# A change to a kernel

A Trainium2 kernel in Tile for eight cores. Each change is traced through the code before it is run; then its result is given, and at the end why.

## The inputs

From the reference program:

~~~python
kernel_name = 'mk_macaron_d1_jaxref_r4_939477'
_drawn_inputs = setup_float32
def setup_float32(seed: int=0):
    np.random.seed(seed)
    _w = jnp.asarray
    def _L0_attn_setup():
        import jax, jax.numpy as jnp
        import numpy as np
        B, N, D, H = (2, 512, 256, 8)
        DH = D // H
        key = jax.random.key(0)
        k0, k1, k2 = jax.random.split(key, 3)
        s = 1.0 / np.sqrt(D).astype(np.float32)
        return {'x': jax.random.normal(k0, (B, N, D), dtype=jnp.float32), 'w_qkv': jax.random.normal(k1, (3 * D, D), dtype=jnp.float32) * s, 'b_qkv': jnp.zeros((3 * D,), dtype=jnp.float32), 'w_o': jax.random.normal(k2, (D, D), dtype=jnp.float32) * s, 'b_o': jnp.zeros((D,), dtype=jnp.float32)}
    _L0_attn_in = _L0_attn_setup()
    def _L0_ffn_setup():
        import jax, jax.numpy as jnp
        import numpy as np
        from functools import partial
        HEADS = 16
        EPS = 1e-12
        def _l2_normalize(z):
            n = jnp.linalg.norm(z, axis=-1, keepdims=True)
            return z / jnp.maximum(n, EPS)
        key = jax.random.key(0)
        kx, kq, kk, kv, ko, kf = jax.random.split(key, 6)
        B, S, D, L = (2, 512, 256, 256)
        scale = 0.02
        return {'x': jax.random.normal(kx, (B, S, D), dtype=jnp.float32), 'Wq': jax.random.normal(kq, (D, L), dtype=jnp.float32) * scale, 'Wk': jax.random.normal(kk, (D, L), dtype=jnp.float32) * scale, 'Wv': jax.random.normal(kv, (D, L), dtype=jnp.float32) * scale, 'Wo': jax.random.normal(ko, (L, D), dtype=jnp.float32) * scale, 'Wff': jax.random.normal(kf, (D, D), dtype=jnp.float32) * scale}
    _L0_ffn_in = _L0_ffn_setup()
    _d = {'L0_attn_x': _L0_attn_in['x'], 'L0_attn_w_qkv': _L0_attn_in['w_qkv'], 'L0_attn_b_qkv': _L0_attn_in['b_qkv'], 'L0_attn_w_o': _L0_attn_in['w_o'], 'L0_attn_b_o': _L0_attn_in['b_o'], 'L0_ffn_Wq': _L0_ffn_in['Wq'], 'L0_ffn_Wk': _L0_ffn_in['Wk'], 'L0_ffn_Wv': _L0_ffn_in['Wv'], 'L0_ffn_Wo': _L0_ffn_in['Wo'], 'L0_ffn_Wff': _L0_ffn_in['Wff']}
    _x0 = _d['L0_attn_x']
    _d['L0_attn_x'] = jax.random.normal(jax.random.fold_in(jax.random.key(0), 1), (8, 1024, 256), dtype=_x0.dtype)
    del _x0
    return _d
def setup_float32(seed=0):
    import zlib
    import numpy as np
    out = dict(_drawn_inputs(seed))
    spreads = {'L0_attn_b_qkv': (0.0, 0.1), 'L0_attn_b_o': (0.0, 0.8)}
    factors = {'L0_ffn_Wq': 8.0, 'L0_ffn_Wk': 8.0}
    for name, (base, spread) in spreads.items():
        noise = np.random.default_rng([zlib.crc32(name.encode()), seed]).standard_normal(out[name].shape)
        drawn = base * np.exp(spread * noise) if base else spread * noise
        out[name] = jnp.asarray(drawn.astype(out[name].dtype))
    for name, factor in factors.items():
        out[name] = (out[name] * factor).astype(out[name].dtype)
    return out
def setup_inputs():
    return {k: jnp.asarray(v).astype(jnp.bfloat16) for k, v in setup_float32(0).items()}
~~~

## The kernel

This version passes the check below. Parts that the changes do not touch are left out, as marked.

~~~python
import random
from contextlib import ExitStack, contextmanager
import concourse.bass as bass
from concourse import mybir
from concourse.libnrt import PhysicalAddress
from concourse.replica_groups import get_dma_mask_from_physical, logical_to_physical_core_id
from concourse.masks import make_identity
BF = mybir.dt.bfloat16
F32 = mybir.dt.float32
I32 = mybir.dt.int32
AF = mybir.ActivationFunctionType
ALU = mybir.AluOpType
AX = mybir.AxisListType
ET = mybir.EngineType
NT = 8
D = 256
H = 16
DH = 16
LN_EPS = 1e-5
L2_EPS2 = 1e-24
S60 = float(2**60)
S26 = float(2**26)
SAFE = (60.0 * 16.0) ** 2
LAG = 11
PAD = 44
class Plan:
    def __init__(self, banks):
        self.ops, self.writers, self.users, self.banks, self.rings = [], {}, {}, banks, {}
        self.early = {}
        self.at = {}
    def op(self, engs, fn, reads=(), writes=(), alloc=None):
        o = dict(engs=engs, fn=fn, deps=[], alloc=alloc, n=len(self.ops), at=max([self.at.get(k, 0.0) for k in reads], default=0.0))
        for k in reads:
            o["deps"] += [w for w in self.writers.get(k, []) if w not in o["deps"]]
        for k in writes:
            self.writers.setdefault(k, []).append(o["n"])
        for k in (*reads, *writes):
            self.users.setdefault(k, []).append(o["n"])
        if alloc:
            self.rings.setdefault(alloc[1], []).append(alloc[0])
        self.ops.append(o)
    def schedule(self, free, window, rng):
        ops, n = self.ops, len(self.ops)
        tailc = [0.0] * n
        for o in reversed(ops):
            tailc[o["n"]] += min(o["engs"].values()) * (1.0 + (rng.random() if rng else 0.0))
            for d in o["deps"]:
                tailc[d] = max(tailc[d], tailc[o["n"]] + 0.15)
        t = dict.fromkeys([e for o in ops for e in o["engs"]], 0.0)
        t.update(free)
        end, where, ring, out = {}, {}, {}, []
        waits = [len(o["deps"]) for o in ops]
        after = [[] for _ in ops]
        for o in ops:
            for d in o["deps"]:
                after[d].append(o["n"])
        open_ = [i for i in range(n) if not waits[i]]
        while open_:
            best = {}
            for i in open_:
                o = ops[i]
                ready = o["at"]
                if o["alloc"]:
                    key, tag = o["alloc"]
                    r = ring.get(tag, 0)
                    if key != self.rings[tag][r]:
                        continue
                    if r >= self.banks[tag]:
                        us = self.users[self.rings[tag][r - self.banks[tag]]]
                        if any(u not in end for u in us):
                            continue
                        ready = max(ready, max(end[u] for u in us) + 0.15)
                cand = None
                for e, c in o["engs"].items():
                    st = max(t[e], ready)
                    for d in o["deps"]:
                        if where[d] == e:
                            lat = 0.0 if e == "P" else 0.13
                        else:
                            lat = 0.2 if where[d] == "P" else 0.17
                        st = max(st, end[d] + lat)
                    if cand is None or st + c < cand[0] + cand[2]:
                        cand = (st, e, c)
                best.setdefault(cand[1], []).append((cand[0], -tailc[i], i, cand[2]))
            pick = None
            for e, cs in best.items():
                lo = min(c[0] for c in cs)
                c = min((c for c in cs if c[0] <= lo + window), key=lambda c: (c[1], c[0]))
                if pick is None or c[0] < pick[0]:
                    pick = (c[0], e, c[2], c[3])
            st, e, i, c = pick
            open_.remove(i)
            end[i], where[i] = st + c, e
            t[e] = st + c
            if ops[i]["alloc"]:
                ring[ops[i]["alloc"][1]] = ring.get(ops[i]["alloc"][1], 0) + 1
            out.append((st, len(out), i, e))
            for j in after[i]:
                waits[j] -= 1
                if not waits[j]:
                    open_.append(j)
        assert len(out) == n
        cost = max(end.values()) + sum(w * end[i] for i, w in self.early.items())
        return cost, sorted(out)
    def issue(self, free=None, tries=150):
        rng = random.Random(1)
        found = [self.schedule(free or {}, w, None) for w in (0.05, 0.1, 0.14, 0.2, 0.3)]
        found += [self.schedule(free or {}, rng.choice((0.05, 0.1, 0.14, 0.2, 0.3)), rng) for _ in range(tries)]
        for _, _, i, e in min(found, key=lambda f: f[0])[1]:
            self.ops[i]["fn"](e)
def input_shard_spec():
    return {"L0_attn_x": (("core_a", "core_b", "hbm"), None, None)}
def kernel(tc, ins, outs):
    nc = tc.nc
# ... lines 115 to 121 left out
    ):
        pools = {}
        x0 = bp.tile([128, NT, D], BF, name="x0")
# ... lines 125 to 129 left out
        def load_w(name, eng):
            t = cp.tile([128, 2, D], BF, name=name)
            eng.dma_start(out=t[:], in_=ins[name].rearrange("(c p) l -> p c l", p=128))
            return t
# ... lines 134 to 138 left out
        wqkv = cp.tile([128, 6, D], BF, name="wqkv")
        nc.sync.dma_start(out=wqkv[:], in_=ins["L0_attn_w_qkv"].rearrange("(c p) l -> p c l", p=128))
        w_o = load_w("L0_attn_w_o", nc.sync)
        brow = cp.tile([128, 768], BF, name="brow")
        borow = cp.tile([128, 2, D], BF, name="borow")
        neghalf = cp.tile([128, NT], F32, name="neghalf")
        nc.gpsimd.memset(neghalf[:], -0.5)
        ident = cp.tile([128, 128], BF, name="ident")
        make_identity(nc, ident[:])
        warm = cp.tile([128, 512], BF, name="warm")
# ... lines 149 to 154 left out
        msk16 = cp.tile([128, 8], F32, name="msk16")
        msk32 = cp.tile([128, 4], F32, name="msk32")
        def head_masks(e):
            nc.vector.tensor_reduce(msk16[:], ident[:].rearrange("p (h e) -> p h e", e=16), AX.X, ALU.add)
            nc.vector.tensor_reduce(msk32[:], ident[:].rearrange("p (h e) -> p h e", e=32), AX.X, ALU.add)
        tiny = cp.tile([128, 1], F32, name="tiny")
        nc.vector.memset(tiny[:], 0.0)
        tout = cp.tile([128, 1], F32, name="tout")
        gsel = cp.tile([128, 2, H], BF, name="gsel")
        ones16 = cp.tile([16, 1], F32, name="ones16")
        erow = cp.tile([128, 128], BF, name="erow")
        mask = cp.tile([128, 2, 4, 32], BF, name="mask")
        xa = bp.tile([128, NT, 264], BF, name="xa")
        urow = cp.tile([128, D], BF, name="urow")
        def late_consts():
            nc.gpsimd.memset(gsel[:], 0.0)
            for g in range(2):
                nc.gpsimd.tensor_copy(gsel[:, g, 8 * g : 8 * g + 8], msk16[:])
            nc.gpsimd.memset(ones16[:], 1.0)
            nc.gpsimd.memset(erow[:], 0.0)
            nc.gpsimd.memset(erow[0:1, :], 1.0)
            for c in range(2):
                nc.gpsimd.tensor_copy(mask[:, c], msk32[:].unsqueeze(2).to_broadcast([128, 4, 32]))
            nc.gpsimd.memset(xa[:, :, D : D + 1], 1.0)
            nc.gpsimd.memset(urow[:], 0.0)
        def S_tile():
            return pools["S"].tile([128, 2, 512], F32, name="S")
        def M_tile(dt=F32, n=512):
            return pools["M"].tile([128, n], dt, name="M")
        @contextmanager
        def bank_pools(**banks):
            with ExitStack() as stack:
                for tag, n in banks.items():
                    pools[tag] = stack.enter_context(tc.psum_pool(name=f"banks_{tag}", bufs=n))
                yield Phase(banks)
        def bank(tag, dt=F32):
            return pools[tag].tile([128, 512], dt, name=tag)
        @contextmanager
        def attention_pools():
            with tc.psum_pool(name="sps", bufs=3) as a, tc.psum_pool(name="aps", bufs=1) as b, tc.psum_pool(name="mps", bufs=1) as c:
                pools.update(S=a, A=b, M=c)
                yield
        def cpy(eng, dst, src):
            if eng is nc.scalar:
                nc.scalar.activation(dst, src, AF.Copy)
            else:
                eng.tensor_copy(dst, src)
        def table(func):
            nc.scalar.activation(tout[:], tiny[:], func)
        table(AF.Exp)
        wT = cp.tile([128, 2, 3, D], BF, name="wT")
        woT = cp.tile([128, 2, D], BF, name="woT")
        wcat = cp.tile([128, 2, 512], BF, name="wcat")
        woTT = cp.tile([128, 2, D], BF, name="woTT")
        bP = cp.tile([128, 3, D], BF, name="bP")
        nbk = cp.tile([128, D], BF, name="nbk")
        bkB = cp.tile([128, D], F32, name="bkB")
        bqf = cp.tile([128, 2], F32, name="bqf")
        def prep_wt(dc):
            ps = M_tile(BF, 1024)
            for ic in range(6):
                nc.tensor.transpose(ps[:, ic * 128 : (ic + 1) * 128], wqkv[:, ic, dc * 128 : (dc + 1) * 128], ident[:])
            for s in range(3):
                nc.vector.tensor_copy(
                    wT[:, dc, s, :].rearrange("p (h e) -> p h e", e=32), ps[:, s * 256 : s * 256 + 256].rearrange("p (e h) -> p h e", h=8)
                )
        def prep_wo():
            ps = M_tile(BF, 1024)
            for jc in range(2):
                for oc in range(2):
                    nc.tensor.transpose(ps[:, (jc * 2 + oc) * 128 : (jc * 2 + oc + 1) * 128], w_o[:, oc, jc * 128 : (jc + 1) * 128], ident[:])
            for mc in range(2):
                for lc in range(2):
                    i = 4 + mc * 2 + lc
                    nc.tensor.transpose(ps[:, i * 128 : (i + 1) * 128], wo[:, lc, mc * 128 : (mc + 1) * 128], ident[:])
            nc.vector.tensor_copy(woT[:].rearrange("p c n -> p (c n)"), ps[:, 0:512])
            nc.vector.tensor_copy(woTT[:].rearrange("p c n -> p (c n)"), ps[:, 512:1024])
        def prep_wcat():
            ps = M_tile()
            for lc in range(2):
                for mc in range(2):
                    nc.tensor.matmul(ps[:, lc * 256 : lc * 256 + 256], woTT[:, mc, lc * 128 : (lc + 1) * 128], wff[:, mc, :], start=mc == 0, stop=mc == 1)
            nc.vector.tensor_scalar(wcat[:, :, 0:D], ps[:].rearrange("p (c n) -> p c n", c=2), S26, None, ALU.mult)
            nc.gpsimd.tensor_copy(wcat[:, :, D:512], wo[:])
        def prep_bias():
            for s in range(3):
                nc.gpsimd.tensor_copy(bP[:, s, :].rearrange("p (h e) -> p h e", e=32), brow[:, s * 256 : s * 256 + 256].rearrange("p (e h) -> p h e", h=8))
            nc.gpsimd.tensor_scalar(nbk[:], bP[:, 1, :], 1024.0, None, ALU.mult)
        def prep_bias2():
            ps = M_tile()
            nc.tensor.matmul(ps[:, 0:256], erow[:], bP[:, 1, :], start=True, stop=True)
            for c in range(2):
                nc.tensor.matmul(ps[:, 256 + c : 257 + c], bP[:, 0, c * 128 : c * 128 + 128], erow[:, 0:1], start=True, stop=True)
            nc.vector.tensor_copy(bkB[:], ps[:, 0:256])
            nc.vector.tensor_copy(bqf[:], ps[:, 256:258])
        def rsqrt(dst, src, n):
            nc.gpsimd.tensor_tensor(dst, src, neghalf[:, 0:n], ALU.pow)
        xnT = bp.tile([128, 2, 1024], BF, name="xnT")
        qP = bp.tile([128, 2, 1024], BF, name="qP")
        kP = bp.tile([128, 2, 1024], BF, name="kP")
        kTz = bp.tile([128, H, 1024], BF, name="kTz")
        v = bp.tile([128, NT, H, DH], BF, name="v")
        z = bp.tile([128, NT, H, DH], BF, name="z")
        zT = bp.tile([128, 2, 1024], BF, name="zT")
        sq = bp.tile([128, 2, 2, 1024], BF, name="sq")
        def hsl(half):
            return slice(half * 512, half * 512 + 512)
        def proj(ps, w, g, half):
            for dc in range(2):
                nc.tensor.matmul(ps, w[:, dc, g * 128 : (g + 1) * 128], xnT[:, dc, hsl(half)], start=dc == 0, stop=dc == 1)
        def k_mask(h, eng, cols=slice(0, 1024)):
            if eng is nc.gpsimd:
                nc.gpsimd.tensor_scalar(kTz[:, h, cols], kP[:, h // 8, cols], msk16[:, h % 8 : h % 8 + 1], 0.0, ALU.mult, ALU.add)
            else:
                nc.vector.tensor_scalar(kTz[:, h, cols], kP[:, h // 8, cols], msk16[:, h % 8 : h % 8 + 1], None, ALU.mult)
        def v_blocks(t0):
            ps = M_tile()
            for i in range(2):
                for dc in range(2):
                    nc.tensor.matmul(ps[:, i * 256 : (i + 1) * 256], xnT[:, dc, (t0 + i) * 128 : (t0 + i + 1) * 128], wv[:, dc, :], start=dc == 0, stop=dc == 1)
            nc.vector.tensor_copy(v[:, t0 : t0 + 2].rearrange("p t h d -> p t (h d)"), ps[:].rearrange("p (t n) -> p t n", t=2))
        def proj1(w, dst, half, g=1):
            ps = M_tile()
            proj(ps[:], w, g, half)
            nc.vector.tensor_copy(dst[:, g, hsl(half)], ps[:])
        def proj0(w, dst, half):
            proj1(w, dst, half, 0)
        def attention(flag, hooks):
            mx = wp.tile([16, 2, 2], F32, name="mx")
            def squares(g):
                for j, src in enumerate((qP, kP)):
                    nc.gpsimd.tensor_tensor(sq[:, j, g, :], src[:, g, :], src[:, g, :], ALU.mult)
            def head_max(j, half):
                ps = M_tile()
                for g in range(2):
                    nc.tensor.matmul(ps[0:16, :], gsel[:, g, :], sq[:, j, g, hsl(half)], start=g == 0, stop=g == 1)
                nc.vector.tensor_reduce(mx[:, j, half : half + 1], ps[0:16, :], AX.X, ALU.max)
            def flag_set():
                mm = wp.tile([16, 2], F32, name="mm")
                nc.vector.tensor_tensor(mm[:], mx[:, :, 0], mx[:, :, 1], ALU.max)
                ok = wp.tile([16, 1], F32, name="ok")
                nc.vector.tensor_tensor(ok[:], mm[:, 0:1], mm[:, 1:2], ALU.mult)
                nc.vector.tensor_scalar(ok[:], ok[:], SAFE, None, ALU.is_le)
                return ok
            def flag_out():
                ps = M_tile()
                nc.tensor.matmul(ps[0:1, 0:1], oks[0][:], ones16[:], start=True, stop=True)
                nc.vector.tensor_copy(flag[:], ps[0:1, 0:1])
            def zT_early():
                ps = M_tile(BF, 1024)
                zf = z[:].rearrange("p t h d -> p t (h d)")
                for t in range(NT):
                    nc.tensor.transpose(ps[:, t * 128 : (t + 1) * 128], zf[:, t, 0:128], ident[:])
                nc.vector.tensor_copy(zT[:, 0, :], ps[:])
            oks = []
            todo = {
# ... lines 311 to 318 left out
                28: [lambda: proj1(wq, qP, 0)],
                33: [lambda: proj1(wq, qP, 1), lambda: [k_mask(h, nc.gpsimd) for h in range(8, 16)]],
                36: [lambda: squares(0)],
                40: [lambda: squares(1)],
# ... lines 323 to 329 left out
            }
            for k_, f in hooks.items():
                todo.setdefault(k_, []).append(f)
            tiles = [(g, kb, h) for g in range(4) for kb in range(8) for h in range(4)]
            acc, Ps, vss, dens = {}, {}, {}, {}
            def av(j):
                g, kb, h = tiles[j]
                if kb == 0 and h == 0:
                    acc[0] = pools["A"].tile([128, NT, 4, DH], F32, name="acc")
                a = acc[0]
                P, vs = Ps.pop(j), vss[j // 4]
                for qb in range(NT):
                    nc.tensor.matmul(
                        a[:, qb, h, :], P[:, qb * 128 : (qb + 1) * 128], vs[:, h, :], start=kb == 0 and h == 0 and qb == 0, stop=kb == 7, skip_group_check=True
                    )
                if kb == 7 and h == 3:
                    nc.vector.tensor_copy(z[:, :, 4 * g : 4 * g + 4, :], a[:])
            n = len(tiles)
            done = 0
            def sums(i):
                g, kb, h = tiles[i]
                last = i >= n - 4
                (den, rd), vs = dens[i // 4], vss[i // 4]
                P = Ps[i]
                if i < n - 3:
                    junk = wp.tile([128, 512], BF, name="junk")
                    nc.vector.tensor_tensor_reduce(junk[:], P[:, 0:512], P[:, 512:1024], 1.0, 0.0, ALU.add, ALU.add, den[:, h : h + 1])
                hs = slice(h, h + 1) if last else slice(0, 4)
                if last or h == 3:
                    nc.vector.reciprocal(rd[:, hs, 0], den[:, hs])
                    hn = hs.stop - hs.start
                    nc.vector.tensor_tensor(
                        vs[:, hs, :], v[:, kb, 4 * g + hs.start : 4 * g + hs.stop, :], rd[:, hs, :].to_broadcast([128, hn, DH]), ALU.mult
                    )
            for i in range(n):
                g, kb, h = tiles[i]
                hd = 4 * g + h
                S = S_tile()
                for half in range(2):
                    nc.tensor.matmul(S[:, half, :], kTz[:, hd, kb * 128 : (kb + 1) * 128], qP[:, hd // 8, hsl(half)], start=True, stop=True)
                P = ppool.tile([128, 1024], BF, name="P")
                Ps[i] = P
                if h == 0:
                    dens[i // 4] = (wp.tile([128, 4], F32, name="den"), wp.tile([128, 4, 1], F32, name="rd"))
                    vss[i // 4] = wp.tile([128, 4, DH], BF, name="vs", bufs=5)
                nc.scalar.activation(
                    P[:], S[:].rearrange("p a b -> p (a b)"), AF.Exp, scale=1.0 / 16.0, accum_out=dens[i // 4][0][:, h : h + 1] if i >= n - 3 else None
                )
                lag = LAG if i < n - 24 else max(8, LAG - (i - (n - 24)) // 3)
                if i == n - 1:
                    lag = 4
                while done <= i - lag:
                    av(done)
                    done += 1
                for f in todo.get(i, []):
                    f()
                if i >= 3:
                    sums(i - 3)
            fv = nc.values_load(flag[0:1, 0:1], min_val=0, max_val=16)
            with tc.If(fv != 16, preferred_fallthrough_block=False):
                redo([Ps[j] for j in range(done, n)], [vss[j] for j in range(done // 4, n // 4)], dens[n // 4 - 1][0], acc[0])
            table(AF.Gelu)
            for i in range(n - 3, n):
                sums(i)
            for j in range(done, n):
                av(j)
        def redo(pending_P, pending_vs, pending_den, acc3):
            with tc.For_i(0, 2) as g2:
                with tc.For_i(0, 8) as hh:
                    h = g2 * 8 + hh
                    acc = M_tile()[:, 0 : NT * DH].rearrange("p (t d) -> p t d", d=DH)
                    for kb in range(8):
                        S = S_tile()
                        for half in range(2):
                            nc.tensor.matmul(
                                S[:, half, :],
                                kTz[:].rearrange("p h n -> p (h n)")[:, bass.ds(h * 1024 + kb * 128, 128)],
                                qP[:].rearrange("p g n -> p (g n)")[:, bass.ds(g2 * 1024 + half * 512, 512)],
                                start=True,
                                stop=True,
                            )
                        Sf = S[:].rearrange("p a b -> p (a b)")
                        nm = wp.tile([128, 1], F32, name="nm")
                        nc.vector.tensor_reduce(nm[:], Sf, AX.X, ALU.max, negate=True)
                        nc.vector.tensor_scalar(nm[:], nm[:], 1.0 / 16.0, None, ALU.mult)
                        P = sq[:, kb % 2, (kb // 2) % 2, :]
                        den = wp.tile([128, 1], F32, name="dn")
                        nc.scalar.activation(P, Sf, AF.Exp, bias=nm[:], scale=1.0 / 16.0, accum_out=den[:])
                        rd = wp.tile([128, 1], F32, name="rd1")
                        nc.vector.reciprocal(rd[:], den[:])
                        vs = wp.tile([128, DH], BF, name="vs1")
                        nc.vector.tensor_scalar(vs[:], v[:].rearrange("p t h d -> p (t h d)")[:, bass.ds(h * DH + kb * D, DH)], rd[:], None, ALU.mult)
                        for qb in range(NT):
                            nc.tensor.matmul(
                                acc[:, qb, :], P[:, qb * 128 : (qb + 1) * 128], vs[:], start=kb == 0 and qb == 0, stop=kb == 7, skip_group_check=True
                            )
                    zc = wp.tile([128, NT, DH], BF, name="zc")
                    nc.vector.tensor_copy(zc[:], acc)
                    zv = z[:].rearrange("p t h d -> p t (h d)")
                    nc.vector.tensor_copy(zv[:, :, bass.ds(h * DH, DH)], zc[:])
            zf = z[:].rearrange("p t h d -> p t (h d)")
            ps = M_tile(BF, 1024)
            for t in range(NT):
                nc.tensor.transpose(ps[:, t * 128 : (t + 1) * 128], zf[:, t, 0:128], ident[:])
            nc.vector.tensor_copy(zT[:, 0, :], ps[:])
            for P in pending_P:
                nc.vector.memset(P[:].bitcast(I32), 0)
            for vs in pending_vs:
                nc.vector.memset(vs[:], 0.0)
            nc.vector.memset(pending_den[:], 1.0)
            nc.vector.tensor_copy(acc3[:], z[:, :, 12:16, :])
        E = dict(A=nc.scalar, V=nc.vector, G=nc.gpsimd)
        junk_as = [cp.tile([128, D], BF, name=f"junk_a{i}") for i in range(2)]
        uniq = [0, 0]
        def junk_a():
            uniq[1] += 1
            return junk_as[uniq[1] % 2][:]
        def T(shape, dt=F32):
            uniq[0] += 1
            return bp.tile(shape, dt, name=f"w{uniq[0]}")
        class Phase(Plan):
            def __init__(self, banks):
                super().__init__(banks)
                self.b = {}
            def take(self, key, tag, dt=F32):
                if key not in self.b:
                    self.b[key] = bank(tag, dt)
                return self.b[key]
            def pe(self, cost, fn, key, tag, reads, dt=F32, first=True):
                def go(e):
                    fn(self.take(key, tag, dt))
                self.op({"P": cost}, go, reads, [key], (key, tag) if first else None)
            def warm_up(self, tag, n, reads):
                first = "W" not in self.b and "W" not in self.users
                self.pe(n / 1200, lambda ps: nc.tensor.matmul(ps[:, 0:n], warm[:, 0:128], warm[:, 0:n], start=True, stop=True), "W", tag, reads, first=first)
            def ln_stats(self, xt, j, name, style, sums=None):
                src = [f"{name}{2 * j}", f"{name}{2 * j + 1}"]
                nm, rs, ve = T([128, 2]), T([128, 2]), T([128, 2])
                if style == "V":
                    mv, sts = T([128, 2, 2]), [T([128, 6]), T([128, 6])]
                    for i in range(2):
                        self.op({"V": 0.335}, lambda e, i=i: nc.vector.bn_stats(sts[i][:], xt[:, 2 * j + i, :]), [src[i]], [f"{name}st{2 * j + i}"])
                        self.op({"V": 0.075}, lambda e, i=i: nc.vector.bn_aggr(mv[:, i, :], sts[i][:]), [f"{name}st{2 * j + i}"], [f"{name}mv{j}"])
                    self.op({"V": 0.07}, lambda e: nc.vector.tensor_scalar(ve[:], mv[:, :, 1], LN_EPS, None, ALU.add), [f"{name}mv{j}"], [f"{name}ve{j}"])
                    self.op({"V": 0.07}, lambda e: nc.vector.tensor_scalar(nm[:], mv[:, :, 0], -1.0, None, ALU.mult), [f"{name}mv{j}"], [f"{name}nm{j}"])
                else:
                    ss = T([128, 2])
                    if sums is None:
                        sums = T([128, NT])
                        for i in range(2):
                            self.op(
                                {"A": 0.36},
                                lambda e, i=i: nc.scalar.activation(junk_a(), xt[:, 2 * j + i, :], AF.Copy, accum_out=sums[:, 2 * j + i : 2 * j + i + 1]),
                                [src[i]],
                                [f"{name}su{j}"],
                            )
                    self.op(
                        {"V": 0.07},
                        lambda e: nc.vector.tensor_scalar(nm[:], sums[:, 2 * j : 2 * j + 2], -1.0 / 256, None, ALU.mult),
                        [*src, f"{name}su{j}"],
                        [f"{name}nm{j}"],
                    )
                    for i in range(2):
                        self.op(
                            {"A": 0.493},
                            lambda e, i=i: nc.scalar.activation(
                                junk_a(), xt[:, 2 * j + i, :], AF.Square, bias=nm[:, i : i + 1], accum_out=ss[:, i : i + 1]
                            ),
                            [src[i], f"{name}nm{j}"],
                            [f"{name}ss{j}"],
                        )
                    self.op(
                        {"V": 0.07}, lambda e: nc.vector.tensor_scalar(ve[:], ss[:], 1.0 / 256, LN_EPS, ALU.mult, ALU.add), [f"{name}ss{j}"], [f"{name}ve{j}"]
                    )
                self.op({"G": 0.664}, lambda e: rsqrt(rs[:], ve[:], 2), [f"{name}ve{j}", f"{name}rs{j - 1}"], [f"{name}rs{j}"])
                return nm, rs
            def ln_scale(self, xt, j, name, st, dst, out, costs):
                nm, rs = st
                nb = T([128, 2])
                for i in range(2):
                    t = 2 * j + i
                    def go(e, i=i, t=t):
                        if e == "V":
                            nc.vector.tensor_scalar(dst(t), xt[:, t, :], nm[:, i : i + 1], rs[:, i : i + 1], ALU.add, ALU.mult)
                        elif e == "G":
                            nc.gpsimd.tensor_tensor(nb[:, i : i + 1], nm[:, i : i + 1], rs[:, i : i + 1], ALU.mult)
                            nc.gpsimd.tensor_scalar(dst(t), xt[:, t, :], rs[:, i : i + 1], nb[:, i : i + 1], ALU.mult, ALU.add)
                        else:
                            nc.gpsimd.tensor_tensor(nb[:, i : i + 1], nm[:, i : i + 1], rs[:, i : i + 1], ALU.mult)
                            nc.scalar.activation(dst(t), xt[:, t, :], AF.Identity, bias=nb[:, i : i + 1], scale=rs[:, i : i + 1])
                    self.op(costs, go, [f"{name}{t}", f"{name}nm{j}", f"{name}rs{j}"], [f"{out}{t}"])
            def transposes(self, key, src, out, t):
                for dc in range(2):
                    k = f"{key}{t // 4}{dc}"
                    def go(ps, dc=dc):
                        o = (t % 4) * 128
                        nc.tensor.transpose(ps[:, o : o + 128], src(t)[:, dc * 128 : (dc + 1) * 128], ident[:])
                    self.pe(0.11, go, k, "T", [f"{out}{t}"], BF, first=k not in self.users)
            def T_evac(self, key, dst, out, half):
                for dc in range(2):
                    k = f"{key}{half}{dc}"
                    self.op({"V": 0.331, "A": 0.478}, lambda e, dc=dc, k=k: cpy(E[e], dst[:, dc, hsl(half)], self.b[k][:]), [k], [f"{out}{half}"])
            def enter(self):
                for t in range(NT):
                    self.transposes("tpn", xn_of, "xn", t)
                    if t % 4 == 3:
                        half = t // 4
                        self.T_evac("tpn", xnT, "xnT", half)
                        for w, dst, nm in ((wk, kP, "k"), (wq, qP, "q")):
                            if nm == "k" and half:
                                continue
                            key = f"p{nm}{half}"
                            self.pe(0.5, lambda ps, w=w, half=half: proj(ps[:], w, 0, half), key, "B", [f"xnT{half}", "W"])
                            self.op(
                                {"A": 0.48, "V": 0.6},
                                lambda e, key=key, dst=dst, half=half: cpy(E[e], dst[:, 0, hsl(half)], self.b[key][:]),
                                [key],
                                [f"{nm}P{half}"],
                            )
                for h in range(4):
                    self.op({"V": 0.263}, lambda e, h=h: k_mask(h, E[e], hsl(0)), ["kP0", "msk"], [f"km{h}"])
            def ffn(self, xt, xo, name, sums=None):
                zf = z[:].rearrange("p t h d -> p t (h d)")
                self.at["z"] = 0.8
                for half in range(2):
                    def tz(ps, half=half):
                        for i in range(4):
                            nc.tensor.transpose(ps[:, i * 128 : (i + 1) * 128], zf[:, 4 * half + i, 128:256], ident[:])
                    self.pe(0.43, tz, f"tz{half}", "T", ["z"], BF)
                    self.op(
                        {"A": 0.478, "V": 0.331},
                        lambda e, half=half: cpy(E[e], zT[:, 1, hsl(half)], self.b[f"tz{half}"][:]),
                        [f"tz{half}"],
                        [f"zT{half}"],
                    )
                for j in range(4):
                    kz, ky = f"z{name}{j}", f"y{name}{j}"
                    def mm(ps, c, o, j=j):
                        for i in range(2):
                            t = 2 * j + i
                            nc.tensor.matmul(
                                ps[:, i * 256 : (i + 1) * 256],
                                zT[:, c, t * 128 : (t + 1) * 128],
                                wcat[:, c, o : o + D],
                                start=c == 0 and i == 0,
                                stop=c == 1,
                                skip_group_check=True,
                            )
                    for key, tag, o in ((ky, "B", 0), (kz, "C", D)):
                        self.pe(0.35, lambda ps, mm=mm, o=o: mm(ps, 0, o), key, tag, [])
                        self.op({"P": 0.35}, lambda e, mm=mm, o=o, key=key: mm(self.b[key], 1, o), [key, f"zT{j // 2}"], [key + "+"])
                    mvy, ssz, sts = T([128, 2, 2]), T([128, 2]), [T([128, 6]), T([128, 6])]
                    t1, m2, r = T([128, 2]), T([128, 2]), T([128, 2])
# ... lines 583 to 637 left out
        order.__enter__()
        def xn_of(t):
            return xa[:, t, 0:D]
        with bank_pools(B=3, T=4, W=1) as ph:
# ... lines 642 to 655 left out
        with attention_pools():
            flag = wp.tile([1, 1], I32, name="flag", bufs=2)
# ... lines 658 to 669 left out
        x1 = bp.tile([128, NT, D], F32, name="x1")
        x2 = bp.tile([128, NT, D], F32, name="x2")
        s1 = bp.tile([128, NT], F32, name="s1")
        s2 = bp.tile([128, NT], F32, name="s2")
        xaT = bp.tile([128, 2, 1024], BF, name="xaT")
        qlT = bp.tile([128, 2, 1024], BF, name="qlT")
        Cs = cp.tile([128, 2, 257], BF, name="Cs")
        sc = cp.tile([128, 2], F32, name="sc")
        T1s = cp.tile([128, 2, D], BF, name="T1s")
        VKm = cp.tile([128, 256], BF, name="VKm")
        A = cp.tile([128, 2, D], BF, name="A")
        with bank_pools(B=4, C=2, T=2) as ph:
            ph.ffn(x0, x1, "x1_", s1)
            for j in range(4):
                st = ph.ln_stats(x1, j, "x1_", "V" if j == 3 else "A", s1)
                ph.ln_scale(x1, j, "x1_", st, xn_of, "xa", {"V": 0.33, "G": 0.8})
            count = [0, 0]
            for t in range(NT):
                for c in range(2):
                    def gram(ps, t=t, c=c):
                        nc.tensor.matmul(ps[:, 0:257], xa[:, t, c * 128 : (c + 1) * 128], xa[:, t, 0:257], start=count[c] == 0, stop=count[c] == 7)
                        count[c] += 1
                    ph.pe(0.215, gram, f"C{c}", "C", [f"xa{t}"], first=t == 0)
                ph.transposes("tpa", xn_of, "xa", t)
            def project_q(half):
                for ic in range(2):
                    def qmm(ps, half=half, ic=ic):
                        for dc in range(2):
                            nc.tensor.matmul(ps[:], wT[:, dc, 0, ic * 128 : (ic + 1) * 128], xaT[:, dc, hsl(half)], start=dc == 0, stop=dc == 1)
                    def qev(e, half=half, ic=ic):
                        ps, dst = ph.b[f"Q{half}{ic}"], qlT[:, ic, hsl(half)]
                        if e == "A":
                            nc.scalar.activation(dst, ps[:], AF.Identity, bias=bqf[:, ic : ic + 1])
                        else:
                            nc.vector.tensor_scalar(dst, ps[:], bqf[:, ic : ic + 1], None, ALU.add)
                    ph.pe(0.53, qmm, f"Q{half}{ic}", "B", [f"xaT{half}"])
                    ph.op({"A": 0.571, "V": 0.658}, qev, [f"Q{half}{ic}"], [f"qlT{half}"])
            for half in range(2):
                ph.T_evac("tpa", xaT, "xaT", half)
            project_q(0)
            for c in range(2):
                ph.op({"V": 0.4} if c == 0 else {"A": 0.32}, lambda e, c=c: (cpy(E[e], Cs[:, c, :], ph.b[f"C{c}"][:, 0:257]), cpy(E[e], sc[:, c : c + 1], ph.b[f"C{c}"][:, 256:257])), [f"C{c}"], ["Cs"])
            def t1mm(ps):
                for c in range(2):
                    for dc in range(2):
                        nc.tensor.matmul(ps[:, c * 256 : c * 256 + 256], Cs[:, dc, c * 128 : (c + 1) * 128], wT[:, dc, 1, :], start=dc == 0, stop=dc == 1)
            ph.pe(0.44, t1mm, "T1", "B", ["Cs"])
            for c in range(2):
                ph.op(
# ... lines 719 to 725 left out
            def umm(ps):
                for dc in range(2):
                    nc.tensor.matmul(ps[0:1, 0:256], Cs[:, dc, 256:257], wT[:, dc, 1, :], start=dc == 0, stop=False)
                nc.tensor.matmul(ps[0:1, 0:256], erow[:, 0:1], nbk[:], start=False, stop=True)
            ph.pe(0.45, umm, "U", "B", ["Cs"])
            ph.op({"A": 0.27}, lambda e: cpy(E[e], urow[0:1, :], ph.b["U"][0:1, 0:256]), ["U"], ["urow"])
            project_q(1)
            def vkmm(ps):
                for c in range(2):
                    cs = slice(c * 128, c * 128 + 128)
                    for dc in range(2):
                        nc.tensor.matmul(ps[:, cs], wT[:, dc, 2, cs], T1s[:, dc, cs], start=dc == 0, stop=False)
                    nc.tensor.matmul(ps[:, cs], bP[:, 2, cs], urow[:, cs], start=False, stop=True)
            ph.pe(0.66, vkmm, "VK", "B", ["T1s", "urow"])
            ph.op(
                {"V": 0.335}, lambda e: nc.vector.tensor_tensor(VKm[:], ph.b["VK"][:, 0:256], mask[:].rearrange("p c a b -> p (c a b)"), ALU.mult), ["VK"], ["VKm"]
            )
            for c in range(2):
                ph.pe(
                    0.22,
                    lambda ps, c=c: nc.tensor.matmul(ps[:, 0:256], VKm[:, c * 128 : (c + 1) * 128], woT[:, c, :], start=True, stop=True),
                    f"A{c}",
                    "B",
                    ["VKm"],
                )
                ph.op({"V": 0.331, "A": 0.265}, lambda e, c=c: cpy(E[e], A[:, c, :], ph.b[f"A{c}"][:, 0:256]), [f"A{c}"], ["A"])
            for k in range(4):
                def delta(ps, k=k):
                    nc.tensor.matmul(ps[:], erow[:], borow[:].rearrange("p a b -> p (a b)"), start=True, stop=False, skip_group_check=True)
                    for i in range(2):
                        t = 2 * k + i
                        for ic in range(2):
                            nc.tensor.matmul(
                                ps[:, i * 256 : (i + 1) * 256], qlT[:, ic, t * 128 : (t + 1) * 128], A[:, ic, :], start=False, stop=ic == 1, skip_group_check=True
                            )
                ph.pe(0.92, delta, f"D{k}", "C", ["A", f"qlT{k // 2}"])
                for i in range(2):
                    t = 2 * k + i
                    ph.op(
                        {"V": 0.335},
                        lambda e, k=k, i=i, t=t: nc.vector.scalar_tensor_tensor(
                            x2[:, t, :], ph.b[f"D{k}"][:, i * 256 : (i + 1) * 256], 1.0, x1[:, t, :], ALU.mult, ALU.add, accum_out=s2[:, t : t + 1]
                        ),
                        [f"D{k}", f"x1_{t}"],
                        [f"x2_{t}"],
                    )
            for t in range(NT):
                ph.warm_up("B", 512, [f"x2_{t}"])
            for j in range(4):
                st = ph.ln_stats(x2, j, "x2_", "V" if j == 3 else "A", s2)
                ph.ln_scale(x2, j, "x2_", st, xn_of, "xn", {"V": 0.33, "G": 0.8})
            for t in range(4):
                ph.warm_up("B", 512, [f"xn{t}"])
            ph.op({"A": 1.4}, lambda e: table(AF.Exp), ["x1_ss2", "gl7"], ["exp"])
            ph.enter()
            ph.issue()
        with attention_pools():
            flag2 = wp.tile([1, 1], I32, name="flag", bufs=2)
            attention(flag2, {})
        every = bp.tile([128, 4, 8, 2 * D], BF, name="every")
        outv = out.rearrange("r (p u f) d -> p u r (f d)", u=4, f=2)
        class Own:
            def __getitem__(self, ix):
                _, t, _ = ix
                return every[:, t // 2, 0, (t % 2) * D : (t % 2 + 1) * D]
        with bank_pools(B=4, C=2, T=2) as ph, tc.collective(replica_groups=[list(range(8))], shared_outs=[every[:]], sems=4) as cc:
# ... lines 792 to 797 left out
                    def phys(r):
                        return logical_to_physical_core_id(root + r, arm.node_id_4, trn_type="TRN2")
# ... lines 800 to 823 left out
~~~

## The check

Each version is built for the chip and then run in the instruction-level simulator with its race detector on. The run must end, and the outputs must be finite and agree with the reference within bounds. A version can fail by a data race, a semaphore race, a deadlock, NaN or inf, wrong values, a read of memory that it has not written, or a refusal by the build. The simulator fills memory that was never written with NaN and refuses most reads of bytes that still belong to an earlier tile. Tile gives a tile its slot at its first write; tiles of one tag take their slots in the order in which the code first writes them, while other ready work may be reordered; a deadlock over slots is found when the kernel is built.

## Change 1, to the kernel above

~~~diff
--- before.py
+++ after.py
@@ -48,6 +48,7 @@
                 tailc[d] = max(tailc[d], tailc[o["n"]] + 0.15)
         t = dict.fromkeys([e for o in ops for e in o["engs"]], 0.0)
         t.update(free)
+        taste = [{e: c * (rng.random() if rng and len(o["engs"]) > 1 else 0.0) for e, c in o["engs"].items()} for o in ops]
         end, where, ring, out = {}, {}, {}, []
         waits = [len(o["deps"]) for o in ops]
         after = [[] for _ in ops]
@@ -79,7 +80,7 @@
                         else:
                             lat = 0.2 if where[d] == "P" else 0.17
                         st = max(st, end[d] + lat)
-                    if cand is None or st + c < cand[0] + cand[2]:
+                    if cand is None or st + c + taste[i][e] < cand[0] + cand[2] + taste[i][cand[1]]:
                         cand = (st, e, c)
                 best.setdefault(cand[1], []).append((cand[0], -tailc[i], i, cand[2]))
             pick = None
@@ -102,7 +103,7 @@
         assert len(out) == n
         cost = max(end.values()) + sum(w * end[i] for i, w in self.early.items())
         return cost, sorted(out)
-    def issue(self, free=None, tries=150):
+    def issue(self, free=None, tries=400):
         rng = random.Random(1)
         found = [self.schedule(free or {}, w, None) for w in (0.05, 0.1, 0.14, 0.2, 0.3)]
         found += [self.schedule(free or {}, rng.choice((0.05, 0.1, 0.14, 0.2, 0.3)), rng) for _ in range(tries)]
@@ -199,6 +200,9 @@
                 nc.scalar.activation(dst, src, AF.Copy)
             else:
                 eng.tensor_copy(dst, src)
+        def warm_pe(ps, n):
+            for _ in range(n):
+                nc.tensor.matmul(ps[:], warm[:, 0:128], warm[:], start=True, stop=True)
         def table(func):
             nc.scalar.activation(tout[:], tiny[:], func)
         table(AF.Exp)
@@ -343,7 +347,8 @@
                         a[:, qb, h, :], P[:, qb * 128 : (qb + 1) * 128], vs[:, h, :], start=kb == 0 and h == 0 and qb == 0, stop=kb == 7, skip_group_check=True
                     )
                 if kb == 7 and h == 3:
-                    nc.vector.tensor_copy(z[:, :, 4 * g : 4 * g + 4, :], a[:])
+                    for i in range(2):
+                        nc.vector.tensor_copy(z[:, 4 * i : 4 * i + 4, 4 * g : 4 * g + 4, :], a[:, 4 * i : 4 * i + 4])
             n = len(tiles)
             done = 0
             def sums(i):
@@ -385,6 +390,7 @@
                     f()
                 if i >= 3:
                     sums(i - 3)
+            warm_pe(M_tile(), 4)
             fv = nc.values_load(flag[0:1, 0:1], min_val=0, max_val=16)
             with tc.If(fv != 16, preferred_fallthrough_block=False):
                 redo([Ps[j] for j in range(done, n)], [vss[j] for j in range(done // 4, n // 4)], dens[n // 4 - 1][0], acc[0])
@@ -392,6 +398,8 @@
             for i in range(n - 3, n):
                 sums(i)
             for j in range(done, n):
+                if j == n - 1:
+                    warm_pe(M_tile(), 2)
                 av(j)
         def redo(pending_P, pending_vs, pending_den, acc3):
             with tc.For_i(0, 2) as g2:
@@ -503,9 +511,11 @@
                     )
                 self.op({"G": 0.664}, lambda e: rsqrt(rs[:], ve[:], 2), [f"{name}ve{j}", f"{name}rs{j - 1}"], [f"{name}rs{j}"])
                 return nm, rs
-            def ln_scale(self, xt, j, name, st, dst, out, costs):
+            def ln_scale(self, xt, j, name, st, dst, out, costs, on_a=False):
                 nm, rs = st
                 nb = T([128, 2])
+                if on_a:
+                    self.op({"V": 0.07}, lambda e: nc.vector.tensor_tensor(nb[:], nm[:], rs[:], ALU.mult), [f"{name}nm{j}", f"{name}rs{j}"], [f"{name}nb{j}"])
                 for i in range(2):
                     t = 2 * j + i
                     def go(e, i=i, t=t):
@@ -515,23 +525,25 @@
                             nc.gpsimd.tensor_tensor(nb[:, i : i + 1], nm[:, i : i + 1], rs[:, i : i + 1], ALU.mult)
                             nc.gpsimd.tensor_scalar(dst(t), xt[:, t, :], rs[:, i : i + 1], nb[:, i : i + 1], ALU.mult, ALU.add)
                         else:
-                            nc.gpsimd.tensor_tensor(nb[:, i : i + 1], nm[:, i : i + 1], rs[:, i : i + 1], ALU.mult)
                             nc.scalar.activation(dst(t), xt[:, t, :], AF.Identity, bias=nb[:, i : i + 1], scale=rs[:, i : i + 1])
-                    self.op(costs, go, [f"{name}{t}", f"{name}nm{j}", f"{name}rs{j}"], [f"{out}{t}"])
-            def transposes(self, key, src, out, t):
+                    if on_a and i:
+                        self.op({"A": 0.4}, go, [f"{name}{t}", f"{name}rs{j}", f"{name}nb{j}"], [f"{out}{t}"])
+                    else:
+                        self.op(costs, go, [f"{name}{t}", f"{name}nm{j}", f"{name}rs{j}"], [f"{out}{t}"])
+            def transposes(self, key, src, out, t, tags=("T", "T")):
                 for dc in range(2):
                     k = f"{key}{t // 4}{dc}"
                     def go(ps, dc=dc):
                         o = (t % 4) * 128
                         nc.tensor.transpose(ps[:, o : o + 128], src(t)[:, dc * 128 : (dc + 1) * 128], ident[:])
-                    self.pe(0.11, go, k, "T", [f"{out}{t}"], BF, first=k not in self.users)
+                    self.pe(0.09, go, k, tags[t // 4], [f"{out}{t}"], BF, first=k not in self.users)
             def T_evac(self, key, dst, out, half):
                 for dc in range(2):
                     k = f"{key}{half}{dc}"
                     self.op({"V": 0.331, "A": 0.478}, lambda e, dc=dc, k=k: cpy(E[e], dst[:, dc, hsl(half)], self.b[k][:]), [k], [f"{out}{half}"])
-            def enter(self):
+            def enter(self, tags=("T", "T")):
                 for t in range(NT):
-                    self.transposes("tpn", xn_of, "xn", t)
+                    self.transposes("tpn", xn_of, "xn", t, tags)
                     if t % 4 == 3:
                         half = t // 4
                         self.T_evac("tpn", xnT, "xnT", half)
@@ -550,12 +562,12 @@
                     self.op({"V": 0.263}, lambda e, h=h: k_mask(h, E[e], hsl(0)), ["kP0", "msk"], [f"km{h}"])
             def ffn(self, xt, xo, name, sums=None):
                 zf = z[:].rearrange("p t h d -> p t (h d)")
-                self.at["z"] = 0.8
+                self.at.update(z0=0.8, z1=1.13)
                 for half in range(2):
                     def tz(ps, half=half):
                         for i in range(4):
                             nc.tensor.transpose(ps[:, i * 128 : (i + 1) * 128], zf[:, 4 * half + i, 128:256], ident[:])
-                    self.pe(0.43, tz, f"tz{half}", "T", ["z"], BF)
+                    self.pe(0.3, tz, f"tz{half}", "T", [f"z{half}"], BF)
                     self.op(
                         {"A": 0.478, "V": 0.331},
                         lambda e, half=half: cpy(E[e], zT[:, 1, hsl(half)], self.b[f"tz{half}"][:]),
@@ -681,8 +693,8 @@
         with bank_pools(B=4, C=2, T=2) as ph:
             ph.ffn(x0, x1, "x1_", s1)
             for j in range(4):
-                st = ph.ln_stats(x1, j, "x1_", "V" if j == 3 else "A", s1)
-                ph.ln_scale(x1, j, "x1_", st, xn_of, "xa", {"V": 0.33, "G": 0.8})
+                st = ph.ln_stats(x1, j, "x1_", "A", s1)
+                ph.ln_scale(x1, j, "x1_", st, xn_of, "xa", {"V": 0.33, "G": 0.8}, on_a=j >= 2)
             count = [0, 0]
             for t in range(NT):
                 for c in range(2):
@@ -690,7 +702,7 @@
                         nc.tensor.matmul(ps[:, 0:257], xa[:, t, c * 128 : (c + 1) * 128], xa[:, t, 0:257], start=count[c] == 0, stop=count[c] == 7)
                         count[c] += 1
                     ph.pe(0.215, gram, f"C{c}", "C", [f"xa{t}"], first=t == 0)
-                ph.transposes("tpa", xn_of, "xa", t)
+                ph.transposes("tpa", xn_of, "xa", t, ("T", "B"))
             def project_q(half):
                 for ic in range(2):
                     def qmm(ps, half=half, ic=ic):
@@ -750,15 +762,22 @@
                 )
                 ph.op({"V": 0.331, "A": 0.265}, lambda e, c=c: cpy(E[e], A[:, c, :], ph.b[f"A{c}"][:, 0:256]), [f"A{c}"], ["A"])
             for k in range(4):
-                def delta(ps, k=k):
-                    nc.tensor.matmul(ps[:], erow[:], borow[:].rearrange("p a b -> p (a b)"), start=True, stop=False, skip_group_check=True)
+                def delta(e, k=k):
+                    ps = ph.b[f"D{k}"]
                     for i in range(2):
                         t = 2 * k + i
                         for ic in range(2):
                             nc.tensor.matmul(
                                 ps[:, i * 256 : (i + 1) * 256], qlT[:, ic, t * 128 : (t + 1) * 128], A[:, ic, :], start=False, stop=ic == 1, skip_group_check=True
                             )
-                ph.pe(0.92, delta, f"D{k}", "C", ["A", f"qlT{k // 2}"])
+                ph.pe(
+                    0.27,
+                    lambda ps: nc.tensor.matmul(ps[:], erow[:], borow[:].rearrange("p a b -> p (a b)"), start=True, stop=False, skip_group_check=True),
+                    f"D{k}",
+                    "C",
+                    [],
+                )
+                ph.op({"P": 0.6}, delta, ["A", f"D{k}", f"qlT{k // 2}"], [f"D{k}+"])
                 for i in range(2):
                     t = 2 * k + i
                     ph.op(
@@ -766,18 +785,18 @@
                         lambda e, k=k, i=i, t=t: nc.vector.scalar_tensor_tensor(
                             x2[:, t, :], ph.b[f"D{k}"][:, i * 256 : (i + 1) * 256], 1.0, x1[:, t, :], ALU.mult, ALU.add, accum_out=s2[:, t : t + 1]
                         ),
-                        [f"D{k}", f"x1_{t}"],
+                        [f"D{k}+", f"x1_{t}"],
                         [f"x2_{t}"],
                     )
             for t in range(NT):
                 ph.warm_up("B", 512, [f"x2_{t}"])
             for j in range(4):
-                st = ph.ln_stats(x2, j, "x2_", "V" if j == 3 else "A", s2)
-                ph.ln_scale(x2, j, "x2_", st, xn_of, "xn", {"V": 0.33, "G": 0.8})
+                st = ph.ln_stats(x2, j, "x2_", "A", s2)
+                ph.ln_scale(x2, j, "x2_", st, xn_of, "xn", {"V": 0.33, "G": 0.8}, on_a=j >= 2)
             for t in range(4):
                 ph.warm_up("B", 512, [f"xn{t}"])
-            ph.op({"A": 1.4}, lambda e: table(AF.Exp), ["x1_ss2", "gl7"], ["exp"])
-            ph.enter()
+            ph.op({"A": 1.4}, lambda e: table(AF.Exp), ["A"], ["exp"])
+            ph.enter(("T", "C"))
             ph.issue()
         with attention_pools():
             flag2 = wp.tile([1, 1], I32, name="flag", bufs=2)
~~~

### Trace

1. Diff in order.
 - `schedule` gets a random `taste` in the engine choice, and `tries` becomes 400.
 - `warm_pe` is new: matmuls from `warm` into a tile of tag M.
 - `av` copies `acc` to `z` in two halves.
 - `warm_pe` runs before `values_load` (4 matmuls) and before the last `av` (2).
 - `ln_scale` gets `on_a`: `nb` comes from a vector op, and odd t goes to ACT. The ACT branch loses its own `nb` line.
 - `transposes` and `enter` get tags. `tpa1*` moves to B and `tpn1*` to C.
 - The `tz` ops read keys `z0` and `z1`.
 - `ln_stats` uses style "A" for j=3.
 - `delta` is split into a bias matmul and an accumulation under `D{k}+`.
 - The Exp table op depends on `A`.

2. Planner. With `rng` None each taste is 0.0; otherwise its keys are the op's engines, so `taste[i][cand[1]]` exists. Taste alters only the choice of engine. `st` is still at least every dependency's end plus latency, so `sorted(out)` puts producers before consumers. The generator is `random.Random(1)`, so one program is built.

3. `warm_pe`. `M_tile()` is [128,512] F32, 2048 bytes, one bank, which matches 512 output columns. Operands are `warm[:, 0:128]` and `warm[:]`, BF, the same tile that `warm_up` uses. Does it take a bank from a live tile? M has one buffer. Its previous tenant is released by its last reader, and the next M tile, `acc` in `redo`, waits only for the four matmuls. Nobody reads the result. `start=True` clears bits in that bank only, and `acc` of tag A lies in another bank, so pending sums keep their bits. At i=127 `lag=4` leaves done=124, so j runs 124..127 and the second burst comes at 127, after `redo`.

4. Split copy. `a` is [128,8,4,16]. For i=0, `a[:, 0:4]` is [128,4,4,16], and `z[:, 0:4, 4g:4g+4, :]` has that shape; i=1 covers 4:8. The eight blocks are all covered, and `i` is local to `av`. The next group's `acc` has one buffer, so it waits for both reads. `tz` half 0 reads z blocks 0..3, columns 128:256, written by g=2,3; half 1 reads blocks 4..7. Tile orders the accesses to `z` by actual bytes. `z0` collides with no key, since `kz` is `zx1_0`.

5. `ln_scale`, j=2, `on_a`. The vector op writes `nb[:]` (both columns) from `nm` and `rs`. For i=0 the engine is V or G; if G, it rewrites `nb[:, 0:1]` with the same product, and Tile orders it against the vector write. For i=1 ACT reads `nb[:, 1:2]`; its plan reads include `nb2`, so it is emitted after the write. bias and scale are [128,1] F32 in SBUF, legal. Could the ACT branch be reached with `nb` unwritten? The printed calls with j<2 give only V and G costs, so that branch is not chosen. The first phase's call lies in lines left out (642 to 655) and cannot be settled; the printed lines show no such caller.

6. Style "A" at j=3. `sums[:, 6:8]` is now read. For `s2`, `accum_out=s2[:, t : t + 1]` runs for t=0..7 and `x2_6`, `x2_7` are in the reads, so those columns are written first. For `s1` the writer is in the omitted part of `ffn`; the array is [128,NT] and the caller passes it whole, but the line for tiles 6 and 7 is unseen. `ss` is written per column by Square before `ve` reads it.

7. `delta`. The bias matmul writes all 512 columns of D{k} with `start=True`. The accumulation reads key `D{k}`, so `ph.b[f"D{k}"]` exists when it runs. Matmuls emitted between the two target other tiles and hence other banks; two live tiles never share one. The Trainium skill's PSUM page confines the clearing to the written bank, so the bits set by the bias survive and `start=False` adds.
 `borow` is F32-free: BF [128,512] against `erow`, as before.

8. Does the evacuation still protect the bank? It now reads `D{k}+`, not `D{k}`, so the planner's `users["D0"]` are the bias and the accumulation only. D2's bias may be emitted at end of accumulation + 0.15, before D0's evacuation at + 0.2. Is D0 overwritten? No: Tile's release of D0 depends on all accessors, including the later evacuation, so D2's first write waits for it. Is that a cycle? D0's evacuation needs D0's accumulation, emitted earlier, and x1. It does not need D2. The evacuation is a vector op and does not stand behind the waiting write in PE's order, so that write does not hold it back.

9. Ring B. T1 needs tpa10's evacuation, which needs xa4..xa7, none of which needs T1. Q00 needs y2. No loop. A BF tile of 512 columns fits the bank. T keeps tz0, tz1, tpa00, tpa01, tpn00, tpn01 on two slots, each pair freed before the next.

10. Ring C with tpn. C is z tiles, C0, C1, D0..D3, tpn10, tpn11. Only the t=4 transpose carries `alloc`; with xn5 on ACT at 0.4 and xn4 possibly on G at 0.8, t=5 may create `tpn10` first, ungated. Could both tpn tiles precede D3 and block it, since tpn's release needs xn7 and so D3? xn5 needs x2_4 and x2_5, then Square, rsqrt (0.664) and scaling, above 1.5 µs after D2's accumulation. D3's bias is open once D1's accumulation ends, and PE takes the lowest start within at most 0.3. D3 is therefore placed well before. For B, the early creation of tpa10 still precedes Q00, gated on the ring counter, and follows y3, whose first half has no reads.

11. Exp op. `A` has writers and its op is emitted after them. Later Square and Identity sit in every table set as fillers per the Trainium skill's ScalarE page, and the builder loads a set when needed. The dropped dependency costs values nothing.

12. Weighing. No printed line gives a certain fault. The remaining exposures are unseen: an ACT cost in the first phase's `ln_scale` (a read of unwritten `nb`), and columns 6 and 7 of `s1`. The riskiest printed access is D2's bias into D0's bank, closed by Tile's release waiting for the `scalar_tensor_tensor` read. The forecast is a pass; a failure would most likely be an unwritten read.

Verdict before the run: it passes the check (chance of passing: 77 in 100).

### Result

The version passed the check.

## Why change 1 passed

A near version deadlocked:

~~~text
concourse.bass_interp.DeadlockException: Deadlock detected!
Tile M_2613 (needed by I-2588, BassTileConditionalBlock from kernel.py::396) is waiting for a slot of tag 'M' (without tag= or offset=, a tile's tag is its name) of pool 'mps' (bufs=1); all of that tag's slots are held by M_2569.
If the tiles on a line above must be live at the same time, raise bufs= for their tag or give some of them another tag.
Core 0, ins I-2794, InstActivation from kernel.py::207 deadlocked waiting for instruction I-2588, BassTileConditionalBlock from kernel.py::396 to start in instruction I-2794
[cut]
~~~

From that version to this one:

~~~diff
--- before.py
+++ after.py
@@ -391,6 +391,5 @@
                 if i >= 3:
                     sums(i - 3)
-            idle = M_tile()
-            warm_pe(idle, 4)
+            warm_pe(M_tile(), 4)
             fv = nc.values_load(flag[0:1, 0:1], min_val=0, max_val=16)
             with tc.If(fv != 16, preferred_fallthrough_block=False):
@@ -401,5 +400,5 @@
             for j in range(done, n):
                 if j == n - 1:
-                    warm_pe(idle, 2)
+                    warm_pe(M_tile(), 2)
                 av(j)
         def redo(pending_P, pending_vs, pending_den, acc3):
~~~

The place that could most easily have broken is the M pool around the conditional. `attention_pools` opens M with one buffer, and `redo` inside `tc.If(fv != 16, ...)` takes M tiles itself: `acc = M_tile()[...]`, then `ps = M_tile(BF, 1024)`. The If is scheduled as one unit, so whatever holds M before it must be finished with M by then.

Here it is. `warm_pe(M_tile(), 4)` gives the first burst its own tile, whose last access is the fourth matmul, before the If. The second burst, `warm_pe(M_tile(), 2)` at j=127, takes a new tile, first written after the If.

The near version kept one tile, `idle`, for both bursts. Its last access lay after the If, so its slot could not be released until the block had run, while the block needed that slot. The message says so: the conditional block needs M_2613, and M_2569 holds all slots of tag M with bufs=1. M_2569 is `idle`, the only M tile in use before the block that still has an access after it; the waiting activation is likely `table(AF.Gelu)`, which follows the If.

The rule comes from the message and the code: where the engines issue in the written order, as under this kernel's `tc.manual_schedule`, no tile of a tag with one slot may be used on both sides of a block that allocates from the same tag. That deadlock was found while building, so nothing of that version reaches a chip.

The trace in hindsight. The forecast was right. Step 3 decided it: the redo tile "waits only for the four matmuls" and the second burst comes "after `redo`". It did not name a tile spanning the If as the danger; step 12 ranked D2's bias higher.

One sentence of step 11 is unsupported for Square: "Square and Identity sit in every table set as fillers per the Trainium skill's ScalarE page". The page names relu, copy, identity and abs as the cheap functions in every set, and does not list Square among them.

Steps 5 and 6 rested on left-out lines; the pass settles, for the simulator, that `nb` and columns 6 and 7 of `s1` are written before they are read. Step 10 rested on estimated times; the build found no slot cycle in ring C.

To carry over. When scratch tiles are added around a conditional block, check for each whether its first and last uses lie on both sides of the block, and whether the block takes a tile of the same tag.
